# A change to a kernel

A Trainium2 kernel in Tile for eight cores. Each change is traced through the code before it is run; then its result is given, and at the end why.

## The inputs

From the reference program:

~~~python
kernel_name = 'mk_xattn_ffn_d1_seqx_r4_22bbc0'
~~~

The reference program's inputs, by name, type and shape, before any split over the cores:

~~~text
x: bfloat16 [8, 256, 512]
ctx_2048: bfloat16 [8, 256, 512]
L0_xattn_ssm_kernel: bfloat16 [32, 512]
L0_xattn_D: bfloat16 [32]
L0_ffn_sw1: bfloat16 [682, 512]
L0_ffn_sw2: bfloat16 [512, 682]
L0_ffn_sw3: bfloat16 [682, 512]
L0_ffn_ew1: bfloat16 [8, 682, 512]
L0_ffn_ew2: bfloat16 [8, 512, 682]
L0_ffn_ew3: bfloat16 [8, 682, 512]
L0_ffn_wr: bfloat16 [8, 512]
~~~

## The kernel

This version passes the check below.

~~~python
import concourse.bass as bass
from concourse import mybir
from concourse.kernels.custom_comms.operand import DstId, remote_transfer
from concourse.libnrt import PhysicalAddress, get_dma_mask_from_physical
from concourse.masks import make_identity
from concourse.replica_groups import logical_to_physical_core_id
F32 = mybir.dt.float32
BF = mybir.dt.bfloat16
FH = mybir.dt.float16
U32 = mybir.dt.uint32
ACT = mybir.ActivationFunctionType
ALU = mybir.AluOpType
GROUPS = [list(range(8))]
C = 96
NI = C // 16
CA = 64
TW = C - CA
LO = 16
CAP = 128
LIM = 0
HD = 682
EPS = 1e-5
def input_shard_spec():
    ax = ("core_a", "core_b", "hbm")
    return {
        "x": (None, ax, None),
        "ctx_2048": (None, ax, None),
        "L0_xattn_ssm_kernel": (ax, None),
        "L0_xattn_D": (ax,),
    }
def shifted(t, lt, h):
    a = t[:]
    return bass.AP(a.tensor, a.offset + lt * 512 + h * 16, [a.ap[0], [1, 8], [64, 8], [1, 8]])
def unshifted(t, lt, h):
    a = t[:]
    return bass.AP(a.tensor, a.offset + lt * 512 + h * 16, [a.ap[0], [0, 8], [64, 8], [1, 8]])
def flip(a, n):
    w = a.ap[-1][1] // n
    return bass.AP(a.tensor, a.offset + w - 1, [a.ap[0], [w, n], [-1, w]] if n > 1 else [a.ap[0], [-1, w]])
def kernel(tc, ins, outs):
    nc = tc.nc
    ET = mybir.EngineType
    with tc.manual_schedule(engines={ET.PE, ET.DVE, ET.Activation, ET.Pool, ET.SP}):
        _body(tc, nc, ins, outs)
def _body(tc, nc, ins, outs):
    x, ctx = ins["x"], ins["ctx_2048"]
    kern, dd, wr = ins["L0_xattn_ssm_kernel"], ins["L0_xattn_D"], ins["L0_ffn_wr"]
    out = outs[0]
    V, A, G, T = nc.vector, nc.scalar, nc.gpsimd, nc.tensor
    with (
        tc.sbuf_pool(name="cst", bufs=1) as cst,
        tc.sbuf_pool(name="big", bufs=1) as big,
        tc.sbuf_pool(name="wrk", bufs=3) as wrk,
        tc.sbuf_pool(name="ybp", bufs=5) as ybp,
        tc.tile_pool(name="dram", bufs=1, space=bass.MemoryType.DRAM) as dram,
        tc.psum_pool(name="ps", bufs=4) as psp,
        tc.psum_pool(name="pa", bufs=1) as pap,
    ):
        def ps(shape, dt_=F32):
            return psp.tile(shape, dt_, name="ps", tag="ps")
        ctx_sb = big.tile([128, 2, 512], BF, name="ctx_sb")
        x_sb = big.tile([128, 2, 512], BF, name="x_sb")
        S = big.tile([128, 4, 512], BF, name="S")
        kd = dram.tile([4, 256], BF, name="kd")
        zz = cst.tile([128, 128], BF, name="zz")
        dbc = cst.tile([128, 4], BF, name="dbc")
        wr_sb = cst.tile([8, 512], BF, name="wr_sb")
        warm = cst.tile([128, 1], F32, name="warm")
        mhalf = cst.tile([128, 2], F32, name="mhalf")
        V.memset(warm[:], 0.0)
        V.memset(zz[:], 0.0)
        V.memset(mhalf[:], -0.5)
        A.activation(warm[:], warm[:], ACT.Silu)
        A.dma_start(out=kd[:, 128:256], in_=kern[:, 0:128])
        nc.sync.dma_start(out=ctx_sb[:], in_=ctx[:, :, :].flatten_outer_dims().rearrange("(t p) l -> p t l", t=2))
        nc.sync.dma_start(out=kd[:, 0:128], in_=zz[0:4, :])
        A.dma_start(out=dbc[:], in_=dd[:].unsqueeze(0).to_broadcast([128, 4]))
        nc.sync.dma_start(out=x_sb[:], in_=x[:, :, :].flatten_outer_dims().rearrange("(t p) l -> p t l", t=2))
        ka = kern[:, :]
        kda = kd[:]
        for h in (0, 2):
            nc.sync.dma_start(out=S[:, h:h + 2, 0:128], in_=bass.AP(kda.tensor, kda.offset + 1 + 256 * h, [[1, 128], [256, 2], [1, 128]]))
        nc.sync.dma_start(out=S[:, :, 128:512], in_=bass.AP(ka.tensor, ka.offset + 1, [[1, 128], [512, 4], [1, 384]]))
        nc.sync.dma_start(out=wr_sb[:], in_=wr[:, :])
        ident = cst.tile([128, 128], BF, name="ident")
        make_identity(nc, ident[:])
        identh = cst.tile([128, 128], FH, name="identh")
        anti = cst.tile([128, 128], BF, name="anti")
        antid = cst.tile([128, 4, 128], BF, name="antid")
        V.tensor_copy(identh[:], ident[:])
        V.tensor_copy(flip(anti[:], 1), ident[:])
        xT = big.tile([128, 4, 256], BF, name="xT")
        nc.sync.dma_start_transpose(xT[:], x[:, :, :].flatten_outer_dims())
        pid = nc.sync.partition_id()
        wT = {}
        wd = {pre: ((ins["L0_ffn_sw1"], ins["L0_ffn_sw3"], ins["L0_ffn_sw2"]) if pre == "s"
                    else tuple(ins["L0_ffn_ew" + n][bass.ds(pid, 1)].rearrange("o a b -> (o a) b") for n in "132"))
              for pre in ("s", "e")}
        cd1 = dram.tile([256, 512], BF, name="cd1")
        cd2 = dram.tile([1024, 128], BF, name="cd2")
        tcs = big.tile([128, 4, 256], BF, name="tcs")
        t2t = big.tile([128, 1024], BF, name="t2t")
        class W2:
            def __init__(self, t, o):
                self.t, self.o = t, o
            def __getitem__(self, k):
                p, ht, c = k
                if ht < 5:
                    return self.t[p, ht, c]
                a, b, _ = c.indices(512)
                return t2t[p, self.o + a:self.o + b]
        def tails():
            for n, pre in enumerate("se"):
                w1, w3, w2 = wd[pre]
                nc.sync.dma_start(out=cd1[n * 128:n * 128 + 64, :], in_=w1[HD - 64:HD, :])
                nc.sync.dma_start(out=cd1[n * 128 + 64:n * 128 + 128, :], in_=w3[HD - 64:HD, :])
                nc.sync.dma_start(out=cd2[n * 512:n * 512 + 512, :], in_=w2[:, HD - 128:HD])
        tails()
        for n, pre in enumerate("se"):
            w1, w3, w2 = wd[pre]
            t1 = big.tile([128, 4, 640], BF, name="w1" + pre)
            t3 = big.tile([128, 4, 640], BF, name="w3" + pre)
            t2 = big.tile([128, 5, 512], BF, name="w2" + pre)
            nc.sync.dma_start_transpose(t1[:], w1[0:640, :])
            nc.sync.dma_start_transpose(t3[:], w3[0:640, :])
            if n == 0:
                nc.sync.dma_start_transpose(tcs[:], cd1[:, :])
            nc.sync.dma_start_transpose(t2[:], w2[:, 0:640])
            if n == 0:
                nc.sync.dma_start_transpose(t2t[:], cd2[:, :])
            wT[pre] = (t1, t3, tcs[:, :, n * 128:n * 128 + 128], W2(t2, n * 512))
        kx = big.tile([128, 128, 16], BF, name="kx")
        qx = big.tile([128, 128, 16], FH, name="qx")
        q_sb = big.tile([128, 2, 512], FH, name="q_sb")
        cf = big.tile([128, 2, 512], BF, name="cf")
        KV = big.tile([128, 2, 4, 4, 256], BF, name="KV")
        P = big.tile([128, 2, 4, 8, 4, 4, 8], BF, name="P")
        st = wrk.tile([128, 2, 6], F32, name="st")
        mv = wrk.tile([128, 2, 2], F32, name="mv")
        ve = wrk.tile([128, 2], F32, name="ve")
        rs = wrk.tile([128, 2], F32, name="rs")
        def heat(n):
            w_ = ps([128, 128])
            for _ in range(n):
                T.matmul(w_[:], zz[:], zz[:], start=True, stop=True)
        def kext(t, lt, h, sh):
            a = kx[:]
            return bass.AP(a.tensor, a.offset + lt * 512 + t * 256 + h * 16, [a.ap[0], [sh, 8], [64, 4], [1, 8]])
        def kv(eng, t, mt, hh=(0, 1, 2, 3)):
            for h in hh:
                eng.tensor_tensor(KV[:, t, mt, h, :].rearrange("p (d b j) -> p d b j", d=8, b=4),
                                  kext(t, mt, h, 0), kext(t, mt, h, 1), ALU.mult)
        def q_bn(t):
            V.bn_stats(st[:, t, :], x_sb[:, t, :])
        def q_rs(t):
            V.bn_aggr(mv[:, t, :], st[:, t, :])
            V.tensor_scalar_add(ve[:, t:t + 1], mv[:, t, 1:2], EPS)
            G.tensor_tensor(rs[:, t:t + 1], ve[:, t:t + 1], mhalf[:, 0:1], ALU.pow)
        def q_apply(t):
            V.tensor_scalar(q_sb[:, t, :], x_sb[:, t, :], mv[:, t, 0:1], rs[:, t:t + 1], ALU.subtract, ALU.mult)
        def q_trans(t):
            p = ps([128, 4, 128], FH)
            for lt in range(4):
                T.transpose(p[:, lt, :], q_sb[:, t, lt * 128:(lt + 1) * 128], identh[:])
            qv = qx[:].rearrange("p (a t g) j -> p a t g j", a=4, t=2)
            pv = p[:].rearrange("p a (g j) -> p a g j", j=8)
            for s in (slice(0, 1), slice(1, 4)):
                A.copy(qv[:, s, t, :, 0:8], pv[:, s])
                A.copy(qv[:, s, t, :, 8:15], qv[:, s, t, :, 0:7])
        heat(24)
        for t in range(2):
            V.tensor_copy(flip(cf[:, t, :], 4), ctx_sb[:, t, :].rearrange("p (a l) -> p a l", a=4))
        tri = cst.tile([128, 128], BF, name="tri")
        ones = cst.tile([128, 128], BF, name="ones")
        iota_x = [cst.tile([128, (CA, C)[t], 8], FH, name="iota_x%d" % t) for t in range(2)]
        kpart = cst.tile([128, 1], F32, name="kpart")
        iota_c = cst.tile([128, 2, 16], F32, name="iota_c")
        iota8 = cst.tile([128, 8], F32, name="iota8")
        G.memset(tri[:], 1.0)
        G.affine_select(out=tri[:], in_=tri[:], compare_op=ALU.is_ge, fill=0.0, base=0, pattern=[[1, 128]], channel_multiplier=-1)
        G.memset(ones[:], 1.0)
        lossy = dict(channel_multiplier=0, allow_small_or_imprecise_dtypes=True)
        G.iota(iota_x[0][:], pattern=[[1, CA], [0, 8]], base=1, **lossy)
        G.iota(iota_x[1][:, 0:CA, :], pattern=[[-1, CA], [0, 8]], base=CA, **lossy)
        G.iota(iota_x[1][:, CA:C, :], pattern=[[1, TW], [0, 8]], base=CA + 1, **lossy)
        G.iota(iota8[:], pattern=[[1, 8]], base=0, channel_multiplier=0, allow_small_or_imprecise_dtypes=True)
        idw = cst.tile([128, 4, 137], BF, name="idw")
        G.tensor_copy(idw[:, :, 0:128], ident[:].unsqueeze(1).to_broadcast([128, 4, 128]))
        G.memset(idw[:, :, 136:137], 1.0)
        G.tensor_tensor(antid[:], anti[:].unsqueeze(1).to_broadcast([128, 4, 128]),
                        dbc[:].unsqueeze(2).to_broadcast([128, 4, 128]), ALU.mult)
        pk = [ps([128, 2, 256], BF) for _ in range(2)]
        for lt in range(4):
            for t in range(2):
                T.transpose(pk[lt // 2][:, lt % 2, t * 128:(t + 1) * 128], cf[:, t, lt * 128:(lt + 1) * 128], ident[:])
        heat(22)
        def pkv(lt):
            return pk[lt // 2][:, lt % 2, :].rearrange("p (g j) -> p g j", j=8)
        V.tensor_copy(kx[:, 0:32, 0:8], pkv(0))
        A.copy(kx[:, 0:32, 8:15], kx[:, 0:32, 0:7])
        V.tensor_copy(kx[:, 32:64, 0:8], pkv(1))
        q_bn(0)
        A.copy(kx[:, 32:64, 8:15], kx[:, 32:64, 0:7])
        A.copy(kx[:, 64:128, 0:8], pk[1][:].rearrange("p a (g j) -> p (a g) j", j=8))
        A.copy(kx[:, 64:128, 8:15], kx[:, 64:128, 0:7])
        kv(V, 0, 0, (0, 1))
        V.tensor_add(S[:, 0:2, 0:128], S[:, 0:2, 0:128], antid[:, 0:2, :])
        kv(V, 0, 0, (2, 3))
        V.tensor_add(S[:, 2:4, 0:128], S[:, 2:4, 0:128], antid[:, 2:4, :])
        kv(G, 0, 2, (0,))
        q_rs(0)
        kv(V, 0, 1)
        q_apply(0)
        kv(G, 0, 2, (1, 2))
        q_bn(1)
        q_rs(1)
        kv(G, 0, 2, (3,))
        kv(G, 0, 3)
        kv(G, 1, 1)
        hs = big.tile([128, 6, 256], BF, name="hs")
        hT = big.tile([128, 6, 5, 8, 16], BF, name="hT")
        accA = [pap.tile([128, 512], F32, name="accA%d" % t, tag="a%d" % t)[:, 0:411].rearrange("p (a c) -> p a c", a=3) for t in range(2)]
        accF = [pap.tile([128, 512], F32, name="accB%d" % t, tag="b%d" % t) for t in range(2)]
        accB = [a[:, 0:137] for a in accF]
        def conv(t, lt, hp, off=False, later=False, mid=None):
            y = ps([128, 2, 256])
            for k in range(2):
                h = 2 * hp + k
                for mt in range(lt + 1):
                    dl = lt - mt
                    rhs = KV[:, t, mt, h, :]
                    T.matmul(y[:, k, :], S[:, h, dl * 128:dl * 128 + 128], rhs, start=(mt == 0), stop=(mt == lt))
                if mid and k == 0:
                    mid()
            if off:
                yb = ybp.tile([128, 2, 256], BF, name="yb")
                A.copy(yb[:], y[:])
                y = yb
            if later:
                return lambda: pmul(t, lt, hp, y)
            pmul(t, lt, hp, y)
        def pmul(t, lt, hp, y):
            for k in range(2):
                h = 2 * hp + k
                qa = qx[:]
                qs = bass.AP(qa.tensor, qa.offset + lt * 512 + t * 256 + h * 16, [qa.ap[0], [1, 8], [64, 4], [1, 8]])
                src_ = y[:, k, :].rearrange("p (d b j) -> p d b j", d=8, b=4)
                V.tensor_tensor(P[:, t, lt, :, :, h, :], src_, qs, ALU.mult)
        def xadd(t):
            T.matmul(accA[t][:, :, 0:128], ident[:], x_sb[:, t, 0:384].rearrange("p (a c) -> p a c", a=3), start=True, stop=False)
            ts = slice(t * 128, (t + 1) * 128)
            for lt in range(3):
                T.matmul(accA[t][:, lt, 128:137], xT[:, lt, ts], idw[:, lt, 128:137], start=False, stop=False)
            T.matmul(accB[t][:, 0:128], ident[:], x_sb[:, t, 384:512], start=True, stop=False)
            T.matmul(accB[t][:, 128:137], xT[:, 3, ts], idw[:, 3, 128:137], start=False, stop=False)
        def dsum(t, lt):
            sl = accA[t][:, lt, :] if lt < 3 else accB[t]
            for d in range(8):
                lh = P[:, t, lt, d].rearrange("p b h j -> p (b h j)")
                T.matmul(sl, lh, idw[:, lt, :], start=False, stop=(d == 7 and lt >= 2))
        st2 = wrk.tile([128, 2, 4, 6], F32, name="st2")
        mv2 = wrk.tile([128, 2, 2], F32, name="mv2")
        ve2 = wrk.tile([128, 2], F32, name="ve2")
        rs2 = wrk.tile([128, 2], F32, name="rs2")
        nm2 = wrk.tile([128, 2], F32, name="nm2")
        xs = [big.tile(sh, FH, name="xs%d" % sh[2]) for sh in ([128, 8, 4, CA], [128, 8, 4 * TW + 2])]
        xr = [big.tile(sh, FH, name="xr%d" % sh[2]) for sh in ([128, 8, 4, CA], [128, 8, 4 * TW + 2])]
        xc = big.tile([128, 4, CAP + TW], FH, name="xc")
        kcs = wrk.tile([128, 8], FH, name="kcs")
        kall = wrk.tile([128, 8, 8], FH, name="kall")
        xn = big.tile([128, 2, 512], FH, name="xn")
        xnT = big.tile([128, 2, 4, 128], FH, name="xnT")
        x1 = big.tile([128, 2, 512], F32, name="x1")
        def ln2_a(t):
            for a in range(3):
                V.bn_stats(st2[:, t, a, :], accA[t][:, a, 0:128])
        def ln2_c(t):
            V.scalar_tensor_tensor(nm2[:, t:t + 1], mv2[:, t, 0:1], -1.0, rs2[:, t:t + 1], ALU.mult, ALU.mult)
            V.tensor_scalar(xn[:, t, 0:384].rearrange("p (a c) -> p a c", a=3), accA[t][:, :, 0:128], mv2[:, t, 0:1], rs2[:, t:t + 1], ALU.subtract, ALU.mult)
            A.activation(xn[:, t, 384:512], accB[t][:, 0:128], ACT.Identity, bias=nm2[:, t:t + 1], scale=rs2[:, t:t + 1])
        def ln2_t(t):
            p = ps([128, 4, 128], FH)
            for lt in range(4):
                T.transpose(p[:, lt, :], xn[:, t, lt * 128:(lt + 1) * 128], identh[:])
            V.tensor_copy(xnT[:, t], p[:])
        def x1copy(t):
            A.copy(x1[:, t, 0:384].rearrange("p (a c) -> p a c", a=3), accA[t][:, :, 0:128])
            A.copy(x1[:, t, 384:512], accB[t][:, 0:128])
        mx = wrk.tile([128, 2, 8], F32, name="mx")
        mi = wrk.tile([128, 2, 8], U32, name="mi")
        oh = wrk.tile([128, 2, 2, 8], BF, name="oh")
        M = wrk.tile([128, 2, 8], BF, name="M")
        pos = wrk.tile([128, 2, 8], FH, name="pos")
        th = wrk.tile([128, 2, 8], F32, name="th")
        nml = wrk.tile([128, 2], F32, name="nml")
        gates = wrk.tile([128, 2, 8], F32, name="gates")
        gm = wrk.tile([128, 2, 8], FH, name="gm")
        oht = big.tile([128, 2, C, 8], FH, name="oht")
        pg = big.tile([128, 2, NI, 8, 16], FH, name="pg")
        PGT = big.tile([128, 2, 5, 128], FH, name="PGT")
        cnt = wrk.tile([128, 2, 8], F32, name="cnt")
        D = wrk.tile([128, 8], F32, name="D")
        Db = wrk.tile([128, 8], BF, name="Db")
        DM = wrk.tile([128, 8], F32, name="DM")
        pM = wrk.tile([128, 8], F32, name="pM")
        kk = wrk.tile([128, 8], F32, name="kk")
        ov = wrk.tile([128, 8], F32, name="ov")
        zof = wrk.tile([128, 4, 16], F32, name="zof")
        offc = wrk.tile([128, 8], F32, name="offc")
        offi = wrk.tile([128, 8], mybir.dt.int32, name="offi")
        self_ = wrk.tile([128, 2, 8, 16], F32, name="self")
        sel = wrk.tile([128, 2, 8, 16], BF, name="sel")
        over = wrk.tile([128, 8], F32, name="over")
        okf = wrk.tile([128, 8], F32, name="okf")
        over_i = wrk.tile([128, 9], mybir.dt.int32, name="over_i")
        gfb = wrk.tile([128, 2, 8], F32, name="gfb")
        swn = wrk.tile([128, 8], F32, name="swn")
        lb = wrk.tile([128, 2, 2, 8], F32, name="lb")
        l9 = wrk.tile([128, 2, 9], F32, name="l9")
        lg = wrk.tile([128, 2, 8], F32, name="lg")
        def logits_s():
            p = ps([128, 8])
            for lt in range(4):
                T.matmul(p[:], ones[:], idw[:, lt, 128:136], start=(lt == 0), stop=(lt == 3))
            V.tensor_scalar_mul(swn[:], p[:], -1.0 / 512)
        def logits_a(t):
            V.tensor_reduce(l9[:, t, :], accA[t][:, :, 128:137].rearrange("p a c -> p c a"), mybir.AxisListType.X, ALU.add)
            V.scalar_tensor_tensor(lb[:, t, 0, :], swn[:], l9[:, t, 8:9], l9[:, t, 0:8], ALU.mult, ALU.add)
        def logits_b(t):
            V.scalar_tensor_tensor(lb[:, t, 1, :], swn[:], accB[t][:, 136:137], lb[:, t, 0, :], ALU.mult, ALU.add)
            V.bn_stats(st2[:, t, 3, :], accB[t][:, 0:128])
            V.tensor_add(lg[:, t, :], lb[:, t, 1, :], accB[t][:, 128:136])
            V.bn_aggr(mv2[:, t, :], st2[:, t, :, :])
            V.max(mx[:, t, :], lg[:, t, :])
            V.tensor_scalar_add(ve2[:, t:t + 1], mv2[:, t, 1:2], EPS)
            V.max_index(mi[:, t, :], mx[:, t, :], lg[:, t, :])
            G.tensor_tensor(rs2[:, t:t + 1], ve2[:, t:t + 1], mhalf[:, 0:1], ALU.pow)
            V.tensor_tensor(oh[:, t], iota8[:].unsqueeze(1).to_broadcast([128, 2, 8]),
                            mi[:, t, 0:2].unsqueeze(2).to_broadcast([128, 2, 8]), ALU.is_equal)
            V.tensor_add(M[:, t, :], oh[:, t, 0, :], oh[:, t, 1, :])
        def gate_th(t):
            V.tensor_add(nml[:, t:t + 1], mx[:, t, 0:1], mx[:, t, 1:2])
            V.tensor_scalar(nml[:, t:t + 1], nml[:, t:t + 1], rs2[:, t:t + 1], -0.5, ALU.mult, ALU.mult)
            A.activation(th[:, t, :], lg[:, t, :], ACT.Tanh, bias=nml[:, t:t + 1], scale=rs2[:, t:t + 1])
        def gate_g(t):
            V.tensor_scalar(th[:, t, :], th[:, t, :], 0.5, 0.5, ALU.mult, ALU.add)
            V.tensor_mul(gates[:, t, :], th[:, t, :], M[:, t, :])
        def position(t):
            pp = accF[0][:, 256 + 32 * t:280 + 32 * t].rearrange("p (a e) -> p a e", a=3)
            T.matmul(pp[:, 0, :], tri[:], M[:, t, :], start=True, stop=True)
            T.matmul(pp[:, 1, :], ones[:], M[:, t, :], start=True, stop=True)
            if t == 0:
                V.tensor_mul(pos[:, 0, :], pp[:, 0, :], M[:, 0, :])
                V.tensor_scalar_max(D[:], pp[:, 1, :], float(LO))
                V.tensor_copy(Db[:], D[:])
                V.tensor_copy(cnt[:, 0, :], pp[:, 1, :])
            else:
                T.matmul(pp[:, 2, :], tri[:], M[:, t, :], start=True, stop=False)
                T.matmul(pp[:, 2, :], ident[:], Db[:], start=False, stop=True)
                V.tensor_mul(DM[:], D[:], M[:, 1, :])
                V.tensor_mul(pM[:], pp[:, 0, :], M[:, 1, :])
                V.scalar_tensor_tensor(kk[:], pp[:, 2, :], float(CA), DM[:], ALU.is_gt, ALU.mult)
                V.tensor_add(pos[:, 1, :], pM[:], kk[:])
            return pp
        def tails_count(pp):
            V.scalar_tensor_tensor(kk[:], pp[:, 1, :], -float(CA), D[:], ALU.add, ALU.add)
            V.tensor_scalar(kcs[:], kk[:], 0.0, float(TW), ALU.max, ALU.min)
            V.tensor_copy(xs[1][:, :, 4 * TW:4 * TW + 2], kcs[:].unsqueeze(2).to_broadcast([128, 8, 2]))
            V.tensor_scalar_add(kk[:], kk[:], -float(TW))
            V.scalar_tensor_tensor(ov[:], cnt[:, 0, :], -float(CA), kk[:], ALU.add, ALU.max)
        def onehot(t, c0, c1):
            V.tensor_tensor(oht[:, t, c0:c1, :], iota_x[t][:, c0:c1, :],
                            pos[:, t, :].unsqueeze(1).to_broadcast([128, c1 - c0, 8]), ALU.is_equal)
        def overflow():
            V.tensor_reduce(over[:], kall[:].rearrange("p s e -> p e s"), mybir.AxisListType.X, ALU.add)
            V.scalar_tensor_tensor(over[:], over[:], -float(CAP), ov[:], ALU.add, ALU.max)
            V.tensor_scalar(okf[:], over[:], float(LIM), None, ALU.is_le)
            V.tensor_copy(over_i[:, 0:8], over[:])
            V.tensor_reduce(over_i[:, 8:9], over[:], mybir.AxisListType.X, ALU.max)
            okb = okf[:].unsqueeze(1).to_broadcast([128, 2, 8])
            V.tensor_tensor(gm[:], gates[:], okb, ALU.mult)
            V.tensor_tensor(gfb[:], gates[:], gm[:], ALU.subtract)
        def pgm(t):
            b0, b1 = ((0, 4), (1, 6))[t]
            V.tensor_tensor(pg[:, t, b0:b1].rearrange("p i e c -> p i c e"),
                            oht[:, t, b0 * 16:b1 * 16].rearrange("p (i c) e -> p i c e", c=16),
                            gm[:, t, :].unsqueeze(1).unsqueeze(1).to_broadcast([128, b1 - b0, 16, 8]), ALU.mult)
        def up_s(t, un, pool):
            t1, t3, tc_, _ = wT["s"]
            hts = ((0, 1), (2, 3), (4,))[un]
            n = len(hts) * 128
            pu = ps([128, 2, 128])
            pv = ps([128, 2, 128])
            sl = wrk.tile([128, 2, 128], BF, name="sls")
            vb = wrk.tile([128, 2, 128], BF, name="vb")
            for w_, p_ in ((t1, pu), (t3, pv)):
                for k, ht in enumerate(hts):
                    for dt_ in range(4):
                        T.matmul(p_[:, k, :], w_[:, dt_, ht * 128:(ht + 1) * 128], xnT[:, t, dt_, :], start=(dt_ == 0), stop=(dt_ == 3))
            if un == 2:
                for dt_ in range(4):
                    T.matmul(pv[:, 1, :], tc_[:, dt_, :], xnT[:, t, dt_, :], start=(dt_ == 0), stop=(dt_ == 3))
            k = len(hts)
            ts = slice(t * 128, (t + 1) * 128)
            A.activation(sl[:, 0:k, :], pu[:, 0:k, :], ACT.Silu)
            if un == 2:
                A.activation(sl[64:128, 1, :], pv[0:64, 1, :], ACT.Silu)
            src_ = pv
            if pool:
                A.copy(vb[:, 0:k, :], pv[:, 0:k, :])
                if un == 2:
                    A.copy(vb[64:128, 1, :], pv[64:128, 1, :])
                src_ = vb
            e_ = G if pool else V
            def fin_():
                e_.tensor_tensor(hs[:, hts[0]:hts[0] + k, ts], src_[:, 0:k, :], sl[:, 0:k, :], ALU.mult)
                if un == 2:
                    e_.tensor_tensor(hs[64:128, 5, ts], src_[64:128, 1, :], sl[64:128, 1, :], ALU.mult)
            return fin_
        pf = {}
        def acc_mm(t, lhsT, rhs, first=False, last=False):
            if t not in pf:
                pf[t] = pap.tile([128, 512], F32, name="pf%d" % t, tag="a%d" % t)
            T.matmul(pf[t][:], lhsT, rhs, start=first, stop=last)
        ph = []
        def down_s(t, h0, h1):
            for ht in range(h0, h1):
                acc_mm(t, hs[:, ht, t * 128:(t + 1) * 128], wT["s"][3][:, ht, :], ht == 0)
        def down_sh(hf):
            if True:
                ph.append(pap.tile([128, 256], F32, name="ph%d" % hf, tag="ab"[hf] + "1"))
                for ht in range(6):
                    T.matmul(ph[hf][:], hs[:, ht, 128:256], wT["s"][3][:, ht, hf * 256:hf * 256 + 256], start=(ht == 0), stop=False)
        p0 = conv(0, 0, 0, True, True)
        p1 = conv(0, 0, 1, True, True)
        p2 = conv(0, 1, 0, True, True)
        p3 = conv(0, 1, 1, True, True)
        q_trans(0)
        p0()
        p1()
        p2()
        p3()
        conv(0, 2, 0, True)
        p = ps([128, 4, 8], BF)
        for lt in range(4):
            T.transpose(p[:, lt, :], wr_sb[:, lt * 128:(lt + 1) * 128], ident[0:8, 0:8])
        A.copy(idw[:, :, 128:136], p[:])
        conv(0, 2, 1, True)
        xadd(0)
        dsum(0, 0)
        q_apply(1)
        kv(V, 1, 0)
        kv(V, 1, 3)
        conv(0, 3, 0, True)
        dsum(0, 1)
        q_trans(1)
        logits_s()
        dsum(0, 2)
        conv(0, 3, 1, True)
        xadd(1)
        kv(G, 1, 2)
        ln2_a(0)
        logits_a(0)
        conv(1, 0, 0, True)
        conv(1, 0, 1, True)
        conv(1, 1, 0, True)
        dsum(0, 3)
        conv(1, 1, 1, True)
        logits_b(0)
        conv(1, 2, 0, True)
        dsum(1, 0)
        G.memset(hs[0:64, 5, :], 0.0)
        G.memset(zof[:], 0.0)
        G.memset(xc[:], 0.0)
        G.iota(kpart[:], pattern=[[0, 1]], base=0, channel_multiplier=1, allow_small_or_imprecise_dtypes=True)
        G.iota(iota_c[:], pattern=[[16, 2], [1, 16]], base=0, **lossy)
        G.memset(hT[0:64, 5, :, :, :], 0.0)
        G.memset(wT["s"][3][0:128 - (HD - 640), 5, :], 0.0)
        p1 = conv(1, 2, 1, True, True)
        p1()
        ln2_c(0)
        dsum(1, 1)
        conv(1, 3, 0, True)
        x1copy(0)
        dsum(1, 2)
        ln2_t(0)
        conv(1, 3, 1, False)
        ln2_a(1)
        logits_a(1)
        pp0 = position(0)
        f0 = up_s(0, 0, True)
        dsum(1, 3)
        logits_b(1)
        f0()
        f1 = up_s(0, 1, True)
        f1()
        f2 = up_s(0, 2, True)
        f2()
        onehot(0, 0, CA)
        pp1 = position(1)
        ln2_c(1)
        onehot(1, LO, CA)
        onehot(1, CA, C)
        tails_count(pp1)
        def comp0(dt_):
            p = ps([128, 8, CA])
            T.matmul(p[:], xn[:, 0, dt_ * 128:(dt_ + 1) * 128], oht[:, 0, 0:CA, :].rearrange("p c e -> p e c"), start=True, stop=False)
            return p
        def comp1(dt_, p):
            T.matmul(p[:, :, LO:CA], xn[:, 1, dt_ * 128:(dt_ + 1) * 128], oht[:, 1, LO:CA, :].rearrange("p c e -> p e c"), start=False, stop=True)
            (A.copy if dt_ % 2 else V.tensor_copy)(xs[0][:, :, dt_, :], p[:])
        with tc.collective(replica_groups=GROUPS, shared_outs=[xr[0][:], xr[1][:], kall[:]], sems=3) as cc:
            pc = [comp0(0), comp0(1)]
            down_s(0, 0, 2)
            comp1(0, pc[0])
            comp1(1, pc[1])
            comp1(2, comp0(2))
            comp1(3, comp0(3))
            ln2_t(1)
            gate_th(0)
            gate_th(1)
            gate_g(0)
            for hf in range(2):
                if hf == 1:
                    G.memset(wT["e"][3][0:128 - (HD - 640), 5, :], 0.0)
                    down_s(0, 2, 6)
                    x1copy(1)
                    for un in range(2):
                        up_s(1, un, False)()
                    for dt_ in range(4):
                        if dt_ == 2:
                            up_s(1, 2, False)()
                        p = ps([128, 8, TW])
                        T.matmul(p[:], xn[:, 1, dt_ * 128:(dt_ + 1) * 128], oht[:, 1, CA:C, :].rearrange("p c e -> p e c"), start=True, stop=True)
                        (A.copy if dt_ % 2 else V.tensor_copy)(xs[1][:, :, dt_ * TW:(dt_ + 1) * TW], p[:])
                fl = (lambda v: v.rearrange("p s a c -> p s (a c)")) if hf == 0 else (lambda v: v)
                inc = cc.remote_dma_broadcast_einops(fl(xr[hf][:]), fl(xs[hf][:]), remote_sem=cc.sems[hf], rearrange="R p S f -> S p R f")
                cc.wait_inc(cc.sems[hf], inc, acquire=[xr[hf][:]])
                if hf == 0:
                    inc = cc.remote_dma_broadcast_einops(kall[:], kcs[:], remote_sem=cc.sems[2], repeat="R p f -> S p R f")
                    cc.wait_inc(cc.sems[2], inc, acquire=[kall[:]])
        gate_g(1)
        overflow()
        pgm(0)
        pgm(1)
        ys = big.tile([128, 4, 512], BF, name="ys")
        yr = big.tile([128, 4, 512], BF, name="yr")
        yc = big.tile([128, 2, 256], BF, name="yc")
        ysh = big.tile([128, 2, 2, 256], BF, name="ysh")
        yrh = big.tile([128, 2, 2, 256], BF, name="yrh")
        fin = big.tile([128, 2, 512], BF, name="fin")
        allf = big.tile([128, 8, 2, 512], BF, name="allf")
        G.memset(allf[:], 0.0)
        KO = (5, 0, 1, 2, 3, 4)
        def compact():
            V.tensor_copy(zof[:, 0, 8:16], xr[1][:, :, 4 * TW])
            for k, sh in enumerate((1, 2, 4)):
                V.tensor_add(zof[:, k + 1, 8:16], zof[:, k, 8:16], zof[:, k, 8 - sh:16 - sh])
            V.tensor_scalar_min(offc[:], zof[:, 3, 7:15], float(CAP))
            V.tensor_copy(offi[:], offc[:])
            V.tensor_tensor(self_[:], iota_c[:].unsqueeze(2).to_broadcast([128, 2, 8, 16]),
                            offc[:].unsqueeze(1).unsqueeze(3).to_broadcast([128, 2, 8, 16]), ALU.add)
            V.tensor_scalar(sel[:], self_[:], kpart[:], None, ALU.is_equal)
        def compact_copy():
            for s_ in range(8):
                o = nc.values_load(offi[0:1, s_:s_ + 1], engines=[mybir.EngineType.DVE], min_val=0, max_val=CAP,
                                   skip_runtime_bounds_check_because="clamped to CAP above")
                V.tensor_copy(xc[:, :, bass.ds(o, TW)], xr[1][:, s_, 0:4 * TW].rearrange("p (a c) -> p a c", a=4))
        def up_e(gq, ht):
            t1, t3, tc_, _ = wT["e"]
            n = (8 * CA, CAP)[gq]
            rhs = [xr[0][:, :, dt_, :] if gq == 0 else xc[:, dt_, 0:CAP] for dt_ in range(4)]
            cs = slice(ht * 128, (ht + 1) * 128)
            sl = wrk.tile([128, 512], BF, name="sl")
            pu = ps([128, 512])
            p0, pv = 0, pu
            if ht < 5:
                for dt_ in range(4):
                    T.matmul(pu[:, 0:n], t1[:, dt_, cs], rhs[dt_], start=(dt_ == 0), stop=(dt_ == 3))
                pv = ps([128, 512])
                for dt_ in range(4):
                    T.matmul(pv[:, 0:n], t3[:, dt_, cs], rhs[dt_], start=(dt_ == 0), stop=(dt_ == 3))
                A.activation(sl[:, 0:n], pu[:, 0:n], ACT.Silu)
            else:
                p0 = 64
                for dt_ in range(4):
                    T.matmul(pu[:, 0:n], tc_[:, dt_, :], rhs[dt_], start=(dt_ == 0), stop=(dt_ == 3))
                A.activation(sl[64:128, 0:n], pu[0:64, 0:n], ACT.Silu)
            if gq == 1:
                V.tensor_tensor(hT[p0:128, ht, 4].rearrange("p s c -> p (s c)"), pv[p0:128, 0:n], sl[p0:128, 0:n], ALU.mult)
                return
            V.tensor_tensor(
                hT[p0:128, ht, 0:4, :, :].rearrange("p i s c -> p s i c"),
                pv[p0:128, 0:n].rearrange("p (s i c) -> p s i c", c=16, s=8),
                sl[p0:128, 0:n].rearrange("p (s i c) -> p s i c", c=16, s=8), ALU.mult)
        def down_e(i):
            py = ps([128, 512])
            for k, ht in enumerate(KO):
                T.matmul(py[:], hT[:, ht, i, :, :].rearrange("p s c -> p (s c)"), wT["e"][3][:, ht, :], start=(k == 0), stop=(k == 5))
            (A.copy if i % 2 else V.tensor_copy)(ys[:, i, :], py[:])
        def down_t(hf):
            py = ps([128, 256])
            for k, ht in enumerate(KO):
                T.matmul(py[:], hT[:, ht, 4, :, :].rearrange("p s c -> p (s c)"), wT["e"][3][:, ht, hf * 256:hf * 256 + 256], start=(k == 0), stop=(k == 5))
            (A.copy if hf else V.tensor_copy)(yc[:, hf, :], py[:])
        def spread(hf):
            for i in range(2):
                p = ps([128, 256])
                T.matmul(p[:], sel[:, i].rearrange("p s c -> p (s c)"), yc[:, hf, :], start=True, stop=True)
                (A.copy if i else V.tensor_copy)(ysh[:, hf, i, :], p[:])
        def pgt(t):
            n = 4 + t
            p = ps([128, n, 128], FH)
            for i in range(n):
                T.transpose(p[:, i, :], pg[:, t, i + t].rearrange("p e c -> p (e c)"), identh[:])
            A.copy(PGT[:, t, 0:n, :], p[:])
        def fallback(e):
            Pf = P[:].rearrange("p t a d b h j -> p (t a d b h j)")
            Kf = KV[:].rearrange("p t a h c -> p (t a h c)")
            f1 = Pf[:, 0:2560].rearrange("p (a h) -> p a h", a=4)
            f3 = Pf[:, 2560:5120].rearrange("p (a h) -> p a h", a=4)
            fc = Pf[:, 5120:5632].rearrange("p (a h) -> p a h", a=4)
            fh = Pf[:, 5632:7168].rearrange("p (a c) -> p a c", a=6)
            f2 = Kf[:, 0:3072].rearrange("p (a d) -> p a d", a=6)
            n1 = Kf[:, 3072:5632].rearrange("p (a d) -> p a d", a=5)
            nk = Kf[:, 5632:6144]
            n2 = [Kf[:, 6144 + a * HD:6144 + (a + 1) * HD] for a in range(3)]
            n2.append(S[:].rearrange("p h f -> p (h f)")[:, 0:HD])
            w1, w3, w2 = (ins["L0_ffn_ew" + n][bass.ds(e, 1)].rearrange("o a b -> (o a) b") for n in "132")
            def tr4(dst, srcs):
                p = ps([128, len(srcs), 128], BF)
                for k, s_ in enumerate(srcs):
                    T.transpose(p[:, k, :], s_, ident[:])
                V.tensor_copy(dst, p[:])
            nc.sync.dma_start(out=n1, in_=w1[0:640, :].rearrange("(a p) d -> p a d", p=128))
            nc.scalar.dma_start(out=nk[0:64, :], in_=w1[HD - 64:HD, :])
            nc.scalar.dma_start(out=nk[64:128, :], in_=w3[HD - 64:HD, :])
            for a in range(4):
                (nc.scalar if a % 2 else nc.sync).dma_start(out=n2[a], in_=w2[a * 128:(a + 1) * 128, :])
            with tc.For_i(0, 5) as a:
                tr4(f1[:, :, bass.ds(a * 128, 128)], [n1[:, bass.ds(a, 1), k * 128:(k + 1) * 128].rearrange("p o d -> p (o d)") for k in range(4)])
            nc.sync.dma_start(out=n1, in_=w3[0:640, :].rearrange("(a p) d -> p a d", p=128))
            tr4(fc, [nk[:, k * 128:(k + 1) * 128] for k in range(4)])
            for a in range(4):
                tr4(f2[:, :, a * 128:(a + 1) * 128], [n2[a][:, k * 128:(k + 1) * 128] for k in range(5)] + [n2[a][:, HD - 128:HD]])
            with tc.For_i(0, 5) as a:
                tr4(f3[:, :, bass.ds(a * 128, 128)], [n1[:, bass.ds(a, 1), k * 128:(k + 1) * 128].rearrange("p o d -> p (o d)") for k in range(4)])
            G.memset(f2[0:128 - (HD - 640), 5, :], 0.0)
            G.memset(fh[0:64, 5, :], 0.0)
            sl = wrk.tile([128, 256], BF, name="slf")
            xt = [xnT[:, :, dt_, :] for dt_ in range(4)]
            with tc.For_i(0, 5) as a:
                pu = ps([128, 256])
                pv = ps([128, 256])
                for p_, f_ in ((pu, f1), (pv, f3)):
                    for dt_ in range(4):
                        T.matmul(p_[:], f_[:, dt_, bass.ds(a * 128, 128)], xt[dt_], start=(dt_ == 0), stop=(dt_ == 3))
                A.activation(sl[:], pu[:], ACT.Silu)
                V.tensor_tensor(fh[:, bass.ds(a, 1), :].rearrange("p o c -> p (o c)"), pv[:], sl[:], ALU.mult)
            pu = ps([128, 256])
            for dt_ in range(4):
                T.matmul(pu[:], fc[:, dt_, :], xt[dt_], start=(dt_ == 0), stop=(dt_ == 3))
            A.activation(sl[64:128], pu[0:64], ACT.Silu)
            V.tensor_tensor(fh[64:128, 5, :], pu[64:128], sl[64:128], ALU.mult)
            for t in range(2):
                py = ps([128, 512])
                for ht in range(6):
                    T.matmul(py[:], fh[:, ht, t * 128:(t + 1) * 128], f2[:, ht, :], start=(ht == 0), stop=(ht == 5))
                V.scalar_tensor_tensor(x1[:, t, :], py[:], gfb[:, t, bass.ds(e, 1)], x1[:, t, :], ALU.mult, ALU.add)
        def comb(t, i, last=False):
            acc_mm(t, PGT[:, t, i - t, :], yr[:, i, :], last=last)
        PIECES = {0: ((0, 0, 2, 0, 512), (1, 2, 4, 0, 512)),
                  1: ((2, 4, 6, 0, 256), (3, 6, 8, 0, 256), (4, 4, 6, 256, 512), (5, 6, 8, 256, 512))}
        def final(cc, t, then=None):
            incs = []
            for arm in tc.SwitchCoreId([mybir.EngineType.Pool, mybir.EngineType.SP]):
                rank = arm.logical % 8
                src = logical_to_physical_core_id(arm.logical, arm.node_id_4)
                dst = logical_to_physical_core_id(arm.logical - rank, arm.node_id_4)
                pa = PhysicalAddress.from_phys(dst, node_id=arm.node_id_4)
                mask = get_dma_mask_from_physical(src, dst)
                eng = [e for e in range(16) if mask >> e & 1]
                per = len(eng) // 2
                q0 = (rank % 4) * 32
                for pc, b0, b1, c0, c1 in PIECES[t]:
                    tr = []
                    for k in range(2):
                        b = b0 + k
                        m = sum(1 << e for e in eng[k * per:(k + 1) * per])
                        tr.append(remote_transfer(
                            dst_ids=[DstId(rid=pa.rid, pnc=pa.pnc)], dma_engine_mask=m,
                            remote_sem=cc.sems[4 + pc].sem, src=fin[b % 4 * 32:(b % 4 + 1) * 32, t, c0:c1],
                            dst=allf[q0:q0 + 32, b, rank // 4, c0:c1]))
                    cc.remote_dma_fused(tr)
                if then:
                    incs = then()
                if rank == 0:
                    for pc, b0, b1, c0, c1 in PIECES[t]:
                        tot = 0
                        for r in range(8):
                            mk = get_dma_mask_from_physical(logical_to_physical_core_id(arm.logical + r, arm.node_id_4), dst)
                            tot += (bin(mk).count("1") // 2) * 2
                        cc.wait_inc(cc.sems[4 + pc], tot, acquire=[allf[:, b0:b1, :, c0:c1]])
                        nc.sync.dma_start(
                            out=out[b0:b1].rearrange("b (c p) l -> p b c l", p=128)[:, :, :, c0:c1],
                            in_=allf[:, b0:b1, :, c0:c1])
            return incs
        with tc.collective(replica_groups=GROUPS, shared_outs=[yr[:], yrh[:], allf[:]], sems=10) as cc:
            def send_y(k, i0, i1):
                isl = slice(i0, i1)
                inc = cc.remote_dma_broadcast_einops(
                    yr[:, isl, :].rearrange("p i d -> p (i d)"), ys[:, isl, :].rearrange("p i d -> p (i d)"),
                    remote_sem=cc.sems[k], rearrange="R (S a) f -> S (R a) f", sizes={"a": 16})
                cc.wait_inc(cc.sems[k], inc, acquire=[yr[:, isl, :]])
            for ht in KO:
                up_e(0, ht)
                if ht == 0:
                    compact()
                if ht == 2:
                    compact_copy()
            pgt(0)
            pgt(1)
            for i in range(4):
                down_e(i)
                if i % 2:
                    send_y(i // 2, i - 1, i + 1)
            any_over = nc.values_load(over_i[0:1, 8:9], min_val=-256, max_val=2048,
                                      skip_runtime_bounds_check_because="a count of at most 256 tokens")
            with tc.If(any_over > LIM, label="fb"):
                with tc.For_i(0, 8) as e:
                    over_e = nc.values_load(over_i[0:1, bass.ds(e, 1)], min_val=-256, max_val=2048,
                                            skip_runtime_bounds_check_because="a count of at most 256 tokens")
                    with tc.If(over_e > LIM):
                        fallback(e)
            for ht in KO:
                up_e(1, ht)
            def send_t():
                return [cc.remote_dma_broadcast_einops(
                    yrh[:, hf].rearrange("p i d -> p (i d)"), ysh[:, hf].rearrange("p i d -> p (i d)"),
                    remote_sem=cc.sems[2 + hf], rearrange="R (S a) f -> S (R a) f", sizes={"a": 16}) for hf in range(2)]
            for i in range(4):
                comb(0, i, i == 3)
            V.tensor_add(fin[:, 0, :], pf[0][:], x1[:, 0, :])
            down_t(0)
            down_t(1)
            spread(0)
            down_sh(0)
            spread(1)
            for hf, inc in enumerate(final(cc, 0, send_t)):
                cc.wait_inc(cc.sems[2 + hf], inc, acquire=[yrh[:, hf]])
            for hf in range(2):
                cs = slice(hf * 256, hf * 256 + 256)
                if hf:
                    down_sh(1)
                for i in range(1, 6):
                    T.matmul(ph[hf][:], PGT[:, 1, i - 1, :], yr[:, i, cs] if i < 4 else yrh[:, hf, i - 4, :],
                             start=False, stop=(i == 5))
                V.tensor_add(fin[:, 1, cs], ph[hf][:], x1[:, 1, cs])
            final(cc, 1)
~~~

## The check

Each version is built for the chip and then run in the instruction-level simulator with its race detector on. The run must end, and the outputs must be finite and agree with the reference within bounds. A version can fail by a data race, a semaphore race, a deadlock, NaN or inf, wrong values, a read of memory that it has not written, or a refusal by the build. The simulator fills memory that was never written with NaN and refuses most reads of bytes that still belong to an earlier tile. Tile gives a tile its slot at its first write; tiles of one tag take their slots in the order in which the code first writes them, while other ready work may be reordered; a deadlock over slots is found when the kernel is built.

## Change 1, to the kernel above

~~~diff
--- before.py
+++ after.py
@@ -368,8 +368,8 @@
             V.tensor_copy(xs[1][:, :, 4 * TW:4 * TW + 2], kcs[:].unsqueeze(2).to_broadcast([128, 8, 2]))
             V.tensor_scalar_add(kk[:], kk[:], -float(TW))
             V.scalar_tensor_tensor(ov[:], cnt[:, 0, :], -float(CA), kk[:], ALU.add, ALU.max)
-        def onehot(t, c0, c1):
-            V.tensor_tensor(oht[:, t, c0:c1, :], iota_x[t][:, c0:c1, :],
+        def onehot(t, c0, c1, e_=V):
+            e_.tensor_tensor(oht[:, t, c0:c1, :], iota_x[t][:, c0:c1, :],
                             pos[:, t, :].unsqueeze(1).to_broadcast([128, c1 - c0, 8]), ALU.is_equal)
         def overflow():
             V.tensor_reduce(over[:], kall[:].rearrange("p s e -> p e s"), mybir.AxisListType.X, ALU.add)
@@ -484,10 +484,11 @@
         x1copy(0)
         dsum(1, 2)
         ln2_t(0)
+        pp0 = position(0)
+        onehot(0, 0, CA, G)
         conv(1, 3, 1, False)
         ln2_a(1)
         logits_a(1)
-        pp0 = position(0)
         f0 = up_s(0, 0, True)
         dsum(1, 3)
         logits_b(1)
@@ -496,12 +497,9 @@
         f1()
         f2 = up_s(0, 2, True)
         f2()
-        onehot(0, 0, CA)
         pp1 = position(1)
         ln2_c(1)
         onehot(1, LO, CA)
-        onehot(1, CA, C)
-        tails_count(pp1)
         def comp0(dt_):
             p = ps([128, 8, CA])
             T.matmul(p[:], xn[:, 0, dt_ * 128:(dt_ + 1) * 128], oht[:, 0, 0:CA, :].rearrange("p c e -> p e c"), start=True, stop=False)
@@ -517,6 +515,8 @@
             comp1(2, comp0(2))
             comp1(3, comp0(3))
             ln2_t(1)
+            onehot(1, CA, C)
+            tails_count(pp1)
             gate_th(0)
             gate_th(1)
             gate_g(0)
@@ -561,8 +561,8 @@
             V.tensor_tensor(self_[:], iota_c[:].unsqueeze(2).to_broadcast([128, 2, 8, 16]),
                             offc[:].unsqueeze(1).unsqueeze(3).to_broadcast([128, 2, 8, 16]), ALU.add)
             V.tensor_scalar(sel[:], self_[:], kpart[:], None, ALU.is_equal)
-        def compact_copy():
-            for s_ in range(8):
+        def compact_copy(sr):
+            for s_ in sr:
                 o = nc.values_load(offi[0:1, s_:s_ + 1], engines=[mybir.EngineType.DVE], min_val=0, max_val=CAP,
                                    skip_runtime_bounds_check_because="clamped to CAP above")
                 V.tensor_copy(xc[:, :, bass.ds(o, TW)], xr[1][:, s_, 0:4 * TW].rearrange("p (a c) -> p a c", a=4))
@@ -716,16 +716,16 @@
                 up_e(0, ht)
                 if ht == 0:
                     compact()
-                if ht == 2:
-                    compact_copy()
+                if 1 <= ht < 4:
+                    compact_copy(range(3 * ht - 3, min(3 * ht, 8)))
+            any_over = nc.values_load(over_i[0:1, 8:9], min_val=-256, max_val=2048,
+                                      skip_runtime_bounds_check_because="a count of at most 256 tokens")
             pgt(0)
             pgt(1)
             for i in range(4):
                 down_e(i)
                 if i % 2:
                     send_y(i // 2, i - 1, i + 1)
-            any_over = nc.values_load(over_i[0:1, 8:9], min_val=-256, max_val=2048,
-                                      skip_runtime_bounds_check_because="a count of at most 256 tokens")
             with tc.If(any_over > LIM, label="fb"):
                 with tc.For_i(0, 8) as e:
                     over_e = nc.values_load(over_i[0:1, bass.ds(e, 1)], min_val=-256, max_val=2048,
~~~

### Trace

1. The diff, in its order:
 - `onehot` gains a parameter `e_=V`, and the compare into `oht` runs on `e_`.
 - `position(0)` moves ahead of `conv(1, 3, 1, False)`. It uses bank tag b0, columns 256 to 279 of `accF[0]`, and `pos`, `D`, `Db`, `cnt`. A new `onehot(0, 0, CA, G)` follows it.
 - The old `onehot(0, 0, CA)` is removed.
 - `onehot(1, CA, C)` and `tails_count(pp1)` move into the first collective, after `ln2_t(1)`. They touch `oht[:, 1, 64:96]`, `kk`, `kcs`, two columns of `xs[1]`, and `ov`.
 - `compact_copy` takes a range and is split over ht 1, 2, 3. It touches `offi` registers, `xc` and `xr[1]`.
 - `any_over` is loaded before `pgt(0)` instead of after the `down_e` and `send_y` loop.

2. Is the GpSimd compare legal? The operands are `oht` (fp16), `iota_x[0]` (fp16, [128, 64, 8]) and `pos[:, 0]` (fp16, broadcast with step 0). All are SBUF tiles from `big`, `cst` and `wrk`, so the ban on GpSimd touching PSUM is not met. The output slice is [128, 64, 8] and so are both inputs. The same engine already runs `tensor_tensor` with a step-0 broadcast for `antid`. For the ALU operation itself, the Trainium skill lists no excluded comparison on this engine; the ordinary elementwise path computes in fp32, where integers up to 64 and their equality are exact. Nothing printed makes it illegal; this remains a small residual risk.

3. Who writes its inputs? `iota_x[0]` comes from `G.iota` early in the body, with each Q7 core serving the same 16 partitions in both instructions. `pos[:, 0, :]` comes from `V.tensor_mul(pos[:, 0, :], pp[:, 0, :], M[:, 0, :])` in `position(0)`, now one call earlier. Tile puts the wait from VectorE to GpSimd. The readers are `comp0` on TensorE and `pgm(0)` on VectorE, both later. `oht[:, 0, 64:96]` was never written for t=0, and `pgm(0)` reads b0=0 to b1=4, columns 0 to 63 only. Closed.

4. Does the earlier `position(0)` find `M[:, 0]`? `logits_b(0)` ends with `V.tensor_add(M[:, t, :], ...)` and stands before `conv(1, 2, 0, True)`. `tri` and `ones` are written far above. So the data exist, by true dependency.

5. Does `start=True` in bank b0 harm an open group? `accB[0]` is columns 0 to 136 of the same bank. Its group is `xadd(0)` followed by `dsum(0, 3)`, whose last matmul carries stop and which precedes `logits_b(0)`. A first matmul clears bits over the bank, not data, so the sums of `accB[0]` remain readable. Its later readers `ln2_c(0)` (ScalarE) and `x1copy(0)` (ScalarE) are both traced before `position(0)`. No later matmul adds to columns 0 to 136 of b0.

6. Could TensorE now write b0 while `x1copy(0)` still reads it on ScalarE? The columns differ but the bank is one, and the Trainium skill's PSUM page counts that as a collision. The two accesses belong to one tile, `accF[0]`, and Tile serialises same-bank accesses of two engines within a tensor. The matmuls therefore wait for `A.copy(x1[:, t, 384:512], accB[t][:, 0:128])`. The VectorE reads of `pp` follow those matmuls, so they follow the copy too. Closed.

7. Can the earlier placement make a cycle? In TensorE order: `ln2_t(0)` transposes, `position(0)` matmuls, then `conv(1, 3, 1)`. The matmuls wait for `M` (VectorE, earlier) and for `x1copy(0)` (ScalarE). `x1copy(0)` waits for `dsum(0, 3)`, which is earlier on TensorE. `position(0)` takes no `ps` slot. On VectorE the five reads and copies of `position(0)` now precede the `pmul` of `conv(1, 3, 1)`, and they wait only on those earlier matmuls and on earlier VectorE instructions. On GpSimd the compare precedes the `f0` products; it waits only for `pos`. No edge points forward.

8. `position(1)` uses columns 288 to 311 of b0, and its inputs `D`, `Db` and `M[:, 1]` are untouched by the move. `kk` is written in `position(1)`, read for `pos[:, 1]`, then rewritten in `tails_count`; all of it is VectorE in program order with Tile tracking.

9. Is `pp1` still alive when `tails_count` reads it inside the collective? The read is `pp[:, 1, :]` in `accF[0]`, tag b0. The later tiles in these pools are `pf0` with tag a0, `ph0` with "a1" and `ph1` with "b1". None uses b0, so no slot is taken over. `down_s(0, 0, 2)` writes a0 only, and `accA[0]` was last read by `x1copy(0)`. No engine other than VectorE touches b0 after `position(1)`. Closed.

10. Does each moved write still precede its reader? `comp1` reads `oht[:, 1, LO:CA]`, columns 16 to 63, written by `onehot(1, LO, CA)`, which stayed outside. Columns 64 to 95 are first read in the hf == 1 matmuls `oht[:, 1, CA:C, :]`, after the move's new place. `kcs` is first read in hf == 0 by the broadcast with `cc.sems[2]`, also after. `xs[1][:, :, 128:130]` is written by `tails_count` and sent at hf 1, whose columns 0 to 127 come from the four dt_ trips of 32. `ov` is read in `overflow()` after the collective. `cnt` and `D` come from `position(0)`.

11. Does a first write of `kcs` or `ov` inside the collective matter? `xs[0]` is also first written there, by `comp1`, and neither moved tile is a shared output. The shared ones are `xr` and `kall`. No increment or wait changes: `sems[0]`, `sems[1]` and `sems[2]` keep their increments and order.

12. The split of `compact_copy`, with KO = (5, 0, 1, 2, 3, 4):
 - ht 0 runs `compact()`, which writes `offi`.
 - ht 1 gives range(0, 3), ht 2 gives range(3, 6), ht 3 gives range(6, min(9, 8)), that is 6 and 7.
 - ht 4 and 5 give nothing.
 All eight sources run once in ascending order. Order matters: each copy writes TW = 32 columns at o, and the next source's copy overwrites the unused tail. It is kept, since all are VectorE copies with tracked overlap on `xc`. The maximum is o = 128, and 128 + 32 = 160 is the width of `xc`. `xc` is first read in `up_e(1, ht)`, later. The VectorE multiplies of `up_e(0, ht)` between them touch `hT` and `sl`, not `xc`.

13. The earlier `any_over`: `over_i[0:1, 8:9]` is written in `overflow()`, before the second collective, and not rewritten after. The load waits on `kall`, whose sends every core issues in the first collective, so no core waits for something a peer sends after the load. The value must live across `pgt`, `down_e` and two `send_y` calls; it is a value from `values_load`, not a hand-rewritten register, and register allocation is not the author's. `pid` likewise is read after its creation, in the weight slices. `fallback` still runs after both, so `P` and `KV` reuse is unmoved.

14. No tile is added or enlarged, so no space sum is needed. Two SBUF inputs of each VectorE compare start at partition 0, so the quadrant hazard does not arise.

15. Weighing: the riskiest new access is the `position(0)` matmul into b0 close behind ScalarE's reads of the same bank. It closes because both use the tile `accF[0]`, whose same-bank accesses Tile orders. What remains is the GpSimd comparison being refused, or the longer-lived register; neither is shown by a line. The forecast is a pass.

Verdict before the run: it passes the check (chance of passing: 87 in 100).

### Result

The version was refused by the build.

~~~text
AssertionError: tensor_tensor on nc.gpsimd: is_equal with in0 dt.float16, in1 dt.float16 and out dt.float16 has no Pool-engine datapath: with a floating-point out the Pool engine runs only pow, or add, subtract and mult on floating-point inputs (neuron-cc: NCC_IBIR766 "the Pool engine only supports pow/add/subtract/mult for float TensorTensor", or NCC_IXCG966 / NCC_IXCG083 when in0 is a 32- or 64-bit integer); use nc.vector.tensor_tensor
~~~

## Trying a fix

The build refuses a GpSimd `tensor_tensor` with `is_equal`, both inputs and the output float16. The line is the compare in `onehot`: `oht`, `iota_x[0]` and `pos` are all declared `FH`. The change brings it to that engine through `e_.tensor_tensor` and the call `onehot(0, 0, CA, G)`; the other two `onehot` calls keep the default `V`. By the message, a `tensor_tensor` with a floating-point output on the Pool engine allows only pow, or add, subtract and mult on floating-point inputs. The remaining `G.tensor_tensor` calls, and `kv` and `fin_` when given `G`, use pow or mult, so no other place repeats the slip. The repair puts this one compare on VectorE, as the message advises. Dropping the argument `G` does that and keeps the early `position(0)` and compare, the moved tail work and the split `compact_copy`.

~~~diff
--- before.py
+++ after.py
@@ -486,5 +486,5 @@
         ln2_t(0)
         pp0 = position(0)
-        onehot(0, 0, CA, G)
+        onehot(0, 0, CA)
         conv(1, 3, 1, False)
         ln2_a(1)
~~~

The compare returns to the engine that ran it in the passing kernel. It needs only `iota_x[0]` and `pos[:, 0]`, both written earlier, and it precedes `comp0` and `pgm(0)`. On VectorE it now stands before the multiply of `conv(1, 3, 1, False)`, on which none of its inputs depends, so no cycle arises. No tile, slot or count changes. The refusal may have hidden a fault in the other moves, chiefly the earlier `any_over` load; none shows in the code. Chance of passing: 90 in 100.

The patched version passed the check.

The run confirms that the build accepts the compare on VectorE and that the moved work passes with it; the patched version was not run on a chip. The patch cures the fault for the check and gives up the move to GpSimd, leaving the parameter `e_` without a second use.

## Why change 1 failed

The operations that the Pool engine accepts for a `tensor_tensor` depend on the output's dtype, and equality is outside the set for a floating-point output. That rule comes from the checker's message. Before the change these lines were protected because `onehot` named `V` outright, so no caller could choose another engine.

On a chip. The build refuses this version, so no program exists and nothing reaches a chip.

The trace in hindsight. Step 2 went wrong. It asked the right question, then took the absence of a listed exclusion as permission. The `antid` product was offered as a precedent, although it shows only that `mult` and a step-0 broadcast are accepted, and exactness of an fp32 compare says nothing about whether the engine has the operation. A survey of the kernel would have raised doubt: every GpSimd `tensor_tensor` there is a product or a pow, while every `is_equal` compare runs on `V`. That is a hint, not a proof. Step 15 did name a refusal of the compare as a remaining risk, but priced it too low.

Two smaller statements are also false. Step 7 speaks of five VectorE reads and copies in `position(0)`, but its `t == 0` branch has four VectorE instructions, which write `pos`, `D`, `Db` and `cnt`. Step 10 says that `kcs` is first read by the broadcast, but `tails_count` reads it first, in the copy into `xs[1]`. Neither slip changes an order or bears on the failure.

The deciding step for the earlier matmuls, step 6, holds. The patched version keeps that placement, the split of step 12 and the early load of step 13, and it passed.

To carry over. When a change moves an elementwise instruction to GpSimd, check its ALU operation together with the dtypes of inputs and output: with a floating-point out the Pool engine's `tensor_tensor` runs only pow, or add, subtract and mult on floating-point inputs, so a float16 `tensor_tensor` with `is_equal` belongs on VectorE.
